# A change to a kernel

A Trainium2 kernel in raw Bass. Each change is traced through the code before it is run; then its result is given, and at the end why.

## The inputs

From the reference program:

~~~python
kernel_name = 'mk_adj_resnorm_d2_adj_64_b86e5b'
_drawn_inputs = setup_inputs
def setup_inputs(seed: int = 0):
    np.random.seed(seed)
    _w = jnp.asarray
    def _rec_inputs():
        import jax
        import jax.numpy as jnp
        _gk = jax.random.key(seed)
        x = -9.806e-05 + 1 * jax.random.normal(jax.random.fold_in(_gk, 1), (8192, 64), jnp.float32)
        _a = jax.random.bernoulli(jax.random.fold_in(_gk, 2), 0.00195312, (8192, 8192))
        adj = _a.astype(jnp.int32)
        return x, adj
    x, adj = _rec_inputs()
    def _L0_gnn_setup():
        import jax, jax.numpy as jnp
        import numpy as np
        ALPHA = 0.2
        NEG_BIG = -9000000000000000.0
        key = jax.random.key(seed)
        k1, k2, k3, k4, k5 = jax.random.split(key, 5)
        N, M, F_in, F_out = (8192, 8192, 64, 64)
        item_embs = jax.random.normal(k1, (N, F_in), dtype=jnp.float32)
        entity_embs = jax.random.normal(k2, (M, F_in), dtype=jnp.float32)
        adj = jax.random.randint(k3, (N, M), 0, 2, dtype=jnp.int32)
        W = jax.random.normal(k4, (F_in, F_out), dtype=jnp.float32)
        a = jax.random.normal(k5, (2 * F_out, 1), dtype=jnp.float32)
        return {'item_embs': item_embs, 'entity_embs': entity_embs, 'adj': adj, 'W': W, 'a': a}
    _L0_gnn_all = _L0_gnn_setup()
    _L0_gnn_in = {k: v for k, v in _L0_gnn_all.items() if k in ('entity_embs', 'W', 'a', )}
    del _L0_gnn_all
    def _L1_gnn_setup():
        import jax, jax.numpy as jnp
        import numpy as np
        N = 20000
        F = 64
        O = 64
        key = jax.random.key(seed)
        k1, k2, k3 = jax.random.split(key, 3)
        x = jax.random.normal(k1, (N, F), dtype=jnp.float32)
        adj = jax.random.randint(k2, (N, N), 0, 2, dtype=jnp.int32)
        stdv = float(np.sqrt(6.0 / (2 * F + O)))
        weight = jax.random.uniform(k3, (2 * F, O), dtype=jnp.float32, minval=-stdv, maxval=stdv)
        bias = jnp.zeros((O,), dtype=jnp.float32)
        return {'x': x, 'adj': adj, 'weight': weight, 'bias': bias}
    _L1_gnn_all = _L1_gnn_setup()
    _L1_gnn_in = {k: v for k, v in _L1_gnn_all.items() if k in ('weight', 'bias', )}
    del _L1_gnn_all
    return {
        "x": x,
        "adj": adj,
        "L0_gnn_entity_embs": _L0_gnn_in["entity_embs"],
        "L0_gnn_W": _L0_gnn_in["W"],
        "L0_gnn_a": _L0_gnn_in["a"],
        "L1_gnn_weight": _L1_gnn_in["weight"],
        "L1_gnn_bias": _L1_gnn_in["bias"],
    }
def setup_inputs(seed=0):
    import zlib
    import numpy as np
    out = dict(_drawn_inputs(seed))
    spreads = {'L1_gnn_bias': (0.0, 0.1)}
    factors = {}
    for name, (base, spread) in spreads.items():
        noise = np.random.default_rng([zlib.crc32(name.encode()), seed]).standard_normal(out[name].shape)
        drawn = base * np.exp(spread * noise) if base else spread * noise
        out[name] = jnp.asarray(drawn.astype(out[name].dtype))
    for name, factor in factors.items():
        out[name] = (out[name] * factor).astype(out[name].dtype)
    return out
~~~

## The kernel

This version passes the check below. Parts that the changes do not touch are left out, as marked.

~~~python
from contextlib import ExitStack
import concourse.bass as bass
from concourse import mybir
F32 = mybir.dt.float32
BF16 = mybir.dt.bfloat16
F16 = mybir.dt.float16
I16 = mybir.dt.int16
I32 = mybir.dt.int32
FP8 = mybir.dt.float8e4
ALU = mybir.AluOpType
ACT = mybir.ActivationFunctionType
AX = mybir.AxisListType
RMAX = bass.bass_isa.ReduceOp.max
P = 128
N = 8192
F = 64
TILES = N // P
IB = 1024
BLOCKS = N // IB
IT = IB // P
PAIR = 2
PAIRS = 4
OCT = PAIR * PAIRS
UNIT = 32
OPU = UNIT // OCT
OPB = TILES // OCT
OCTS = BLOCKS * OPB
RING = 6
PW = PAIR * IB
FE = F + 1
XW = 2 * F + 2
XU = 2 * F + 1
BIG = float(2 ** 17)
SLOPE = 0.2
REST = 1.0 - SLOPE
CODES = 32760.0
LO = 2048.0
EPS = 1e-5
FREE = 2
HALF = 512
def gnn_program(nc, x_t, adj_t, ent_t, w_t, a_col, wt1, bias1, out):
    s_row = nc.dram_tensor("s_row", (TILES, P), F32, kind="Internal").ap()
    edges = nc.dram_tensor("edges", (OCTS * PAIRS, P, PW // 2), I16, kind="Internal").ap()
    x16_d = nc.dram_tensor("x16_d", (BLOCKS, P, IT * XW), F16, kind="Internal").ap()
    x1_d = nc.dram_tensor("x1_d", (BLOCKS, P, IT * F), F32, kind="Internal").ap()
    ctx = ExitStack()
    with ctx:
        def sb(name, shape, dt):
            return ctx.enter_context(nc.sbuf_tensor(name, shape, dt))
        def sem(name):
            return ctx.enter_context(nc.semaphore(name))
        off = sb("off", [P, RING * OCT * IB], BF16)
# ... lines 53 to 56 left out
        prob = sb("prob", [P, 2, IB], F32)
        ent = sb("ent", [P, TILES, FE], F32)
        s_bc = sb("s_bc", [P, 2 * IB], F32)
        rows = sb("rows", [3, 2, IB], BF16)
# ... lines 61 to 63 left out
        t_hi = sb("t_hi", [P, TILES], F32)
        ident = sb("ident", [P, P], F32)
        ident16 = sb("ident16", [P, P], BF16)
        negbig = sb("negbig", [P, P], BF16)
        onesr = sb("onesr", [3, P], BF16)
# ... lines 69 to 73 left out
        mom = sb("mom", [P, 8, IT], F32)
# ... lines 75 to 79 left out
        maxes = sb("maxes", [P, 2, IT], F32)
        decay = sb("decay", [P, IT], F32)
        acc0 = sb("acc0", [P, IT, FE], F32)
        acc1 = sb("acc1", [P, IT, FE], F32)
        xblk = sb("xblk", [P, IT, F], F32)
        ya = sb("ya", [P, IT, F], F32)
        yb = sb("yb", [P, IT, F], F32)
# ... lines 87 to 93 left out
        e_all = off[:, 2 * TILES * F:4 * TILES * F].bitcast(F32).rearrange("p (t f) -> p t f", f=F)
        tmp = off[:, 4 * TILES * F:6 * TILES * F].bitcast(F32).rearrange("p (t f) -> p t f", f=F)
        EW = OCT * IB
        edge2 = off[:, 0:OPB * EW // 2].bitcast(FP8).rearrange("p (v n) -> p v n", v=OPB)
        x16_all = adjb[:, 0:3, :].rearrange("p a b -> p (a b)")[:, 0:TILES * XW // 2].bitcast(F16)\
            .rearrange("p (b t w) -> p b t w", b=BLOCKS, t=IT)
        bestf = cand[:, :].bitcast(F32)
        agg = ent[:, 0:18, :].rearrange("p a b -> p (a b)")[:, 0:9 * XU].rearrange("p (t w) -> p t w", t=9)
        nx = prob[:, 0, :].rearrange("p (t w) -> p t w", t=IT)
        nxT = prob[:, 1, :]
        ps = ctx.enter_context(nc.psum_tensor("ps", [P, 8, HALF], F32))
        score = [ps[:, 2 * n:2 * n + 2, :].rearrange("p a b -> p (a b)") for n in range(2)]
        sums = ps[:, 4:6, 0:4 * FE].rearrange("p a (t w) -> p a t w", t=4)
        sums_flat = ps[:, 4:6, 0:4 * FE]
        turn = ps[:, 6:8, :].rearrange("p a (t w) -> p (a t) w", w=P)
        turn16 = ps[0:3 * IT, 6, 0:HALF].bitcast(BF16)[:, 0:P]
        agg_ps = [ps[:, 3 * n:3 * n + 3, 0:3 * XU] for n in range(2)]
# ... lines 111 to 121 left out
        sbc_ld = sem("sbc_ld")
# ... lines 123 to 129 left out
        oct_done = sem("oct_done")
# ... lines 131 to 133 left out
        epi_a = sem("epi_a")
# ... lines 135 to 140 left out
        rows_ld = sem("rows_ld")
        rows_due = sem("rows_due")
        shift_in = sem("shift_in")
        decay_in = sem("decay_in")
        relu_in = sem("relu_in")
        score_in = sem("score_in")
        prob_in = sem("prob_in")
        sums_free = sem("sums_free")
        xblk_ld = sem("xblk_ld")
        elu_in = sem("elu_in")
        elu_out = sem("elu_out")
        var_in = sem("var_in")
# ... lines 153 to 155 left out
        x1_st = sem("x1_st")
        x1_free = sem("x1_free")
        e2_ld = [sem(f"e2_ld{v}") for v in range(OPB)]
        x2_ld = [sem(f"x2_ld{b}") for b in range(BLOCKS)]
        e2_used = sem("e2_used")
        agg_free = sem("agg_free")
        nx_ld = sem("nx_ld")
        nx_in = sem("nx_in")
        nx_x_in = sem("nx_x_in")
# ... lines 165 to 168 left out
        out_st = sem("out_st")
        block = ctx.enter_context(nc.Block())
        def whole(ap):
            return ap.rearrange("a p n -> (a p) n")
        def over_f(ap):
            return ap.unsqueeze(2).to_broadcast([P, IT, F])
        def over_t(ap):
            return ap.unsqueeze(1).to_broadcast([P, IT, F])
        def pair_of(o, k):
            return off[:, bass.ds((o % RING) * (OCT * IB) + k * PW, PW)]
        def edge_load(sp, b, v):
            sp.dma_start(edge2[:, v, :].bitcast(I16).rearrange("p (k n) -> p k n", k=PAIRS),
                         edges[bass.ds(b * (OPB * PAIRS) + v * PAIRS, PAIRS)]
                         .rearrange("k p n -> p k n")).then_inc(e2_ld[v], 16)
        @block.sync
        def _(sp):
            sp.dma_start(e_all, ent_t.rearrange("p (t f) -> p t f", f=F)).then_inc(ld_in, 16)
            sp.dma_start(w_s[:], w_t).then_inc(ld_in, 16)
            sp.dma_start(a_s[:], a_col).then_inc(ld_in, 16)
# ... lines 188 to 201 left out
            for k in range(PAIRS):
                sp.wait_ge(pair_done, (OCTS - 1) * PAIRS + k + 1)
                sp.dma_start(edges[(OCTS - 1) * PAIRS + k], edge[:, k, :].bitcast(I16)).then_inc(edge_st[k], 16)
            for b in range(BLOCKS):
                if b == BLOCKS - 1:
                    sp.wait_ge(oct_done, OCTS)
                    for k in range(PAIRS):
                        sp.wait_ge(edge_st[k], 16 * OCTS)
                    for v in range(OPB):
                        edge_load(sp, 0, v)
                sp.wait_ge(x16_st, 16 * (b + 1))
                sp.dma_start(x16_all[:, b], x16_d[b].rearrange("p (t w) -> p t w", t=IT)).then_inc(x2_ld[b], 16)
            with sp.Fori(1, BLOCKS) as b:
                for v in range(OPB):
                    sp.wait_ge(e2_used, (b - 1) * OPB + (v + 1))
                    edge_load(sp, b, v)
        @block.gpsimd
        def _(pool):
# ... lines 220 to 258 left out
            def block_of(b, more):
                load_rows(b, 0)
                if more:
                    pool.wait_ge(sbc_ld, b * 16 + 16)
                    pool.wait_ge(oct_done, b * OPB)
                    load_s(b + 1)
                load_rows(b, 1)
                finish_x1(b - 1)
                load_x(b)
            with pool.Fori(1, BLOCKS - 1) as b:
                block_of(b, True)
            block_of(BLOCKS - 1, False)
            finish_x1(BLOCKS - 1)
            pool.wait_ge(x1_st, 16 * BLOCKS)
            for b in range(BLOCKS):
                pool.wait_ge(var_in, BLOCKS + b + 1)
                pool.tensor_tensor(mom[:, 7, :], mom[:, 6, :], half[:, :], ALU.pow).then_inc(var_out, 1)
        @block.vector
        def _(dve):
            V = nc.vector
            at = [0]
            def link(ins, sem_, base=0):
                at[0] += 1
                ins.then_inc(sem_, 1)
                dve.wait_ge(sem_, base + at[0])
            V.memset(a_bc[:].rearrange("p a b -> p (a b)"), 1.0).then_inc(prep, 1)
            V.memset(onesr[:], 1.0).then_inc(prep, 1)
            V.memset(ones[:], 1.0).then_inc(prep, 1)
            V.memset(ent[:, :, F:FE], 1.0).then_inc(prep, 1)
            V.memset(x16[:, :, 2 * F:2 * F + 1], 1.0).then_inc(prep, 1)
            V.memset(x16[:, :, 2 * F + 1:XW], 0.0).then_inc(prep, 1)
            V.memset(sums_flat, 0.0).then_inc(sums_free, 1)
            at[0] = 6
            dve.wait_ge(pool_c, 3)
            V.tensor_scalar(negbig[:], ident[:], -BIG, None, ALU.mult).then_inc(prep, 1)
            V.tensor_copy(ident16[:], ident[:]).then_inc(prep, 1)
            at[0] = 8
            dve.wait_ge(prep, 8)
# ... lines 297 to 302 left out
            def over_tiles(ap):
                return ap.unsqueeze(1).to_broadcast([P, TILES, F])
# ... lines 305 to 323 left out
            link(V.tensor_scalar(t_hi[:], t_lo[:], REST, None, ALU.mult), prep)
            V.tensor_scalar(t_lo[:], t_lo[:], SLOPE, None, ALU.mult).then_inc(const_in, 1)
            dve.wait_ge(pe_prep, 3)
            link(V.tensor_scalar(mean_e[:], ps[:, 6, 2 * F:3 * F], 1.0 / N, None, ALU.mult), prep)
            def sweep_a(o, c, oo, ring_free=True, first=False):
                if ring_free:
                    dve.wait_ge(oct_done, o - (RING - 1))
                for k in range(PAIRS):
                    if not first:
                        dve.wait_ge(edge_st[k], o * 16)
                    dve.wait_ge(adj_ld[k], o * 16 + 16)
                    pair = pair_of(o, k)
                    V.tensor_scalar(pair, adjb[:, k, :], 0.0, None, ALU.is_le).then_inc(off_in, 1)
                    V.tensor_scalar(edge[:, k, :], adjb[:, k, :], 1.0, None, ALU.is_equal,
                                    saturate=False).then_inc(pair_done, 1)
                    dve.wait_ge(off_in, o * PAIRS + (k + 1))
                    if not first or k:
                        dve.wait_ge(best_up, o * PAIRS + k)
                    for n in range(PAIR):
                        tile_off = off[:, bass.ds((o % RING) * (OCT * IB) + (k * PAIR + n) * IB, IB)]
                        jt = (c * OPU + oo) * OCT + (k * PAIR + n)
                        V.tensor_scalar(cand[:, n * IB:(n + 1) * IB], tile_off, 0.0,
                                        code[:, bass.ds(jt, 1)], ALU.is_equal, ALU.mult).then_inc(cand_in, 1)
                    dve.wait_ge(cand_in, o * OCT + (k + 1) * PAIR)
                    V.tensor_tensor(best[:], best[:], cand[:], ALU.max).then_inc(best_up, 1)
            STATS = 8
            def stats(b, c):
                u = 2 * b + c
                at[0] = 0
                def step(ins):
                    link(ins, stat_step, u * STATS)
                dve.wait_ge(best_up, (u + 1) * (OPU * PAIRS))
                V.tensor_tensor(bestf, best[:, 0:IB], best[:, IB:PW], ALU.max).then_inc(best_in, 1)
                dve.wait_ge(best_T, u + 1)
                step(V.tensor_reduce(stat[:, 0, :], turn, AX.X, ALU.max))
                step(V.tensor_scalar(stat[:, 1, :], stat[:, 0, :], small[:, 5:6], small[:, 7:8],
                                     ALU.mult, ALU.add))
                s_b = s_col[:, bass.ds(b * IT, IT)]
                step(V.tensor_tensor(stat[:, 2, :], stat[:, 1, :], s_b, ALU.add))
                step(V.scalar_tensor_tensor(maxes[:, c, :], stat[:, 2, :], SLOPE, stat[:, 2, :],
                                            ALU.mult, ALU.max))
                step(V.scalar_tensor_tensor(stat[:, 3, :], s_b, SLOPE, maxes[:, c, :],
                                            ALU.mult, ALU.subtract))
                step(V.tensor_copy(parts[:, 0, :], stat[:, 3, :]))
                step(V.tensor_tensor(stat[:, 4, :], stat[:, 3, :], parts[:, 0, :], ALU.subtract))
                step(V.tensor_copy(parts[:, 1, :], stat[:, 4, :]))
                V.tensor_tensor(parts[:, 2, :], stat[:, 4, :], parts[:, 1, :], ALU.subtract).then_inc(parts_in, 1)
                if c == 1:
                    V.tensor_tensor(shift[:], maxes[:, 0, :], maxes[:, 1, :], ALU.subtract).then_inc(shift_in, 1)
                dve.wait_ge(parts_T, u + 1)
                if not (isinstance(u, int) and u == 0):
                    dve.wait_ge(rows_ld, u * 16)
                V.tensor_copy(partT[:, :], turn16).then_inc(partT_in, 1)
                assert at[0] == STATS
            def evac0(b):
                dve.wait_ge(oct_done, b * OPB + OPU)
                V.tensor_copy(acc0[:, :, :].rearrange("p (a t) w -> p a t w", a=2), sums).then_inc(epi_a, 1)
                dve.wait_ge(epi_a, b + 1)
                V.memset(sums_flat, 0.0).then_inc(sums_free, 1)
            EPI = 16
            def evac1(b, zero):
                at[0] = 0
                def step(ins):
                    link(ins, epi_step, b * EPI)
                dve.wait_ge(decay_in, b + 1)
                step(V.tensor_tensor(acc0[:, :, :], acc0[:, :, :],
                                     decay[:, :].unsqueeze(2).to_broadcast([P, IT, FE]), ALU.mult))
                dve.wait_ge(oct_done, b * OPB + OPB)
                step(V.tensor_tensor(acc1[:, :, :].rearrange("p (a t) w -> p a t w", a=2), sums,
                                     acc0[:, :, :].rearrange("p (a t) w -> p a t w", a=2), ALU.add))
                if zero:
                    V.memset(sums_flat, 0.0).then_inc(sums_free, 1)
                else:
                    for n in range(2):
                        dve.wait_ge(prob_in, BLOCKS * TILES + FREE)
                        V.memset(agg_ps[n], 0.0).then_inc(agg_free, 1)
                den = acc1[:, :, F:FE].rearrange("p t o -> p (t o)")
                step(V.tensor_scalar(mom[:, 0, :], den, 0.0, None, ALU.is_equal))
                step(V.tensor_tensor(mom[:, 1, :], den, mom[:, 0, :], ALU.add))
                step(V.reciprocal(mom[:, 2, :], mom[:, 1, :]))
                dve.wait_ge(x1_free, b + 1)
                step(V.tensor_tensor(ya[:], acc1[:, :, 0:F], over_f(mom[:, 2, :]), ALU.mult))
                step(V.tensor_tensor(yb[:], over_t(mean_e[:]), over_f(mom[:, 0, :]), ALU.mult))
                step(V.tensor_tensor(ya[:], ya[:], yb[:], ALU.add))
                dve.wait_ge(xblk_ld, b * 16 + 16)
                step(V.tensor_tensor(ya[:], ya[:], xblk[:], ALU.add))
                V.tensor_scalar(yb[:], ya[:], 0.0, None, ALU.min).then_inc(elu_in, 1)
            def norm(step, b):
                step(V.tensor_reduce(mom[:, 3, :], ya[:], AX.X, ALU.add))
# ... lines 413 to 418 left out
            def layer0_end(b):
                at[0] = 9
                def step(ins):
                    link(ins, epi_step, b * EPI)
                dve.wait_ge(elu_out, b + 1)
                step(V.scalar_tensor_tensor(ya[:], ya[:], 0.0, yb[:], ALU.max, ALU.add))
                step(V.scalar_tensor_tensor(ya[:], ya[:], -1.0, xblk[:], ALU.add, ALU.add))
                norm(step, b)
                V.tensor_tensor(ya[:], ya[:], over_f(mom[:, 7, :]), ALU.mult).then_inc(epi_b, 1)
                dve.wait_ge(epi_b, b * 3 + 1)
                V.tensor_copy(x16[:, :, 0:F], ya[:]).then_inc(epi_b, 1)
                dve.wait_ge(epi_b, b * 3 + 2)
                V.tensor_tensor(yb[:], ya[:], x16[:, :, 0:F], ALU.subtract).then_inc(epi_b, 1)
                dve.wait_ge(epi_b, b * 3 + 3)
                V.tensor_scalar(x16[:, :, F:2 * F], yb[:], LO, None, ALU.mult).then_inc(x16_in, 1)
                assert at[0] == EPI
            def clear_best(b):
                V.memset(best[:].bitcast(I32), 0).then_inc(best_clear, 1)
                dve.wait_ge(best_clear, b + 1)
# ... lines 438 to 442 left out
            for oo in range(OPU):
                sweep_a(OPU + oo, 1, oo, OPU + oo >= RING)
            stats(0, 1)
            def block_of(b):
                clear_best(b)
                sweep_a(b * OPB, 0, 0, True)
                evac0(b - 1)
                with dve.Fori(1, OPU) as oo:
                    sweep_a(b * OPB + oo, 0, oo, True)
                stats(b, 0)
                sweep_a(b * OPB + OPU, 1, 0, True)
                evac1(b - 1, True)
                with dve.Fori(1, OPU) as oo:
                    sweep_a(b * OPB + OPU + oo, 1, oo, True)
                stats(b, 1)
                layer0_end(b - 1)
            with dve.Fori(1, BLOCKS) as b:
                block_of(b)
            last = BLOCKS - 1
            evac0(last)
            evac1(last, False)
            layer0_end(last)
            FIN = 10
            def layer1_end(b, n, more):
                at[0] = 0
                def step(ins):
                    link(ins, fin_step, b * FIN)
                dve.wait_ge(e2_used, (b + 1) * OPB)
                step(V.tensor_copy(agg.rearrange("p (a t) w -> p a (t w)", a=3), agg_ps[n]))
                if more:
                    V.memset(agg_ps[n], 0.0).then_inc(agg_free, 1)
                step(V.reciprocal(mom[:, 0, :], agg[:, 0:IT, 2 * F:XU].rearrange("p t o -> p (t o)")))
                if b == 0:
                    dve.wait_ge(x1_st, 16 * BLOCKS)
                else:
                    dve.wait_ge(out_st, b * 16)
                step(V.scalar_tensor_tensor(ya[:], agg[:, 0:IT, F:2 * F], 1.0 / LO, agg[:, 0:IT, 0:F],
                                            ALU.mult, ALU.add))
                V.tensor_tensor(nx[:, :, 0:F], ya[:], over_f(mom[:, 0, :]), ALU.mult).then_inc(nx_in, 1)
                dve.wait_ge(y_ps, b + 1)
                step(V.tensor_tensor(ya[:], ps[:, 6, :].rearrange("p (t f) -> p t f", f=F), xblk[:], ALU.add))
                step(V.tensor_tensor(ya[:], ya[:], over_t(bias_s[:]), ALU.add))
                norm(step, b + BLOCKS)
                V.tensor_tensor(ya[:], ya[:], over_f(mom[:, 7, :]), ALU.mult).then_inc(out_in, 1)
                assert at[0] == FIN
            dve.wait_ge(ld_w, 32)
            for b in range(BLOCKS):
                layer1_end(b, b % 2, b + 2 < BLOCKS)
        @block.scalar
        def _(act):
            A = nc.scalar
            def octet(b, c, oo):
                o = b * OPB + (c * OPU + oo)
                srow = s_bc[:, bass.ds((b % 2) * IB, IB)]
                def relu(t):
                    jt = (c * OPU + oo) * OCT + t
                    act.wait_ge(prob_in, o * OCT + (t + 1))
                    A.activation(score[t % 2], srow, ACT.Relu, scale=REST,
                                 bias=t_hi[:, bass.ds(jt, 1)]).then_inc(relu_in, 1)
                relu(0)
                for t in range(OCT):
                    if t + 1 < OCT:
                        relu(t + 1)
                    jt = (c * OPU + oo) * OCT + t
                    act.wait_ge(score_in, o * OCT + (t + 1))
                    A.activation(prob[:, t % 2, :], score[t % 2], ACT.Exp,
                                 bias=t_lo[:, bass.ds(jt, 1)]).then_inc(prob_in, 1)
            def exp_decay(b):
                act.wait_ge(shift_in, b + 1)
                A.activation(decay[:], shift[:], ACT.Exp).then_inc(decay_in, 1)
            def exp_elu(b):
                act.wait_ge(elu_in, b + 1)
                A.activation(yb[:], yb[:], ACT.Exp).then_inc(elu_out, 1)
            def block_of(b, elu):
                act.wait_ge(sbc_ld, b * 16 + 16)
                with act.Fori(0, OPU // 2) as oo:
                    octet(b, 0, oo)
                if elu:
                    exp_elu(b - 1)
                with act.Fori(OPU // 2, OPU) as oo:
                    octet(b, 0, oo)
                exp_decay(b)
                with act.Fori(0, OPU) as oo:
                    octet(b, 1, oo)
            act.sem_inc(prob_in, FREE)
            act.wait_ge(const_in, 3)
            act.wait_ge(pe_prep, 4)
            block_of(0, False)
            with act.Fori(1, BLOCKS) as b:
                block_of(b, True)
            exp_elu(BLOCKS - 1)
            act.wait_ge(x1_st, 16 * BLOCKS)
            for b in range(BLOCKS):
                if b:
                    act.wait_ge(out_in, b)
                    act.dma_start(out[b - 1], ya[:].rearrange("p t f -> p (t f)")).then_inc(out_st, 16)
                act.dma_start(xblk[:].rearrange("p t f -> p (t f)"), x1_d[b]).then_inc(nx_ld, 16)
                act.wait_ge(nx_ld, 16 * (b + 1))
                A.copy(nx[:, :, F:2 * F], xblk[:]).then_inc(nx_x_in, 1)
                act.wait_ge(nx_T, b + 1)
                A.copy(nxT, turn.rearrange("p t w -> p (t w)")).then_inc(nxT_in, 1)
            act.wait_ge(out_in, BLOCKS)
            act.dma_start(out[BLOCKS - 1], ya[:].rearrange("p t f -> p (t f)")).then_inc(out_st, 16)
            act.wait_ge(out_st, 16 * BLOCKS)
        @block.tensor
        def _(pe):
            M = nc.tensor.matmul
# ... lines 550 to 564 left out
            def turn_best(u):
                pe.wait_ge(best_in, u + 1)
                for t in range(IT):
                    ins = nc.tensor.transpose(turn[:, t, :], bestf[:, t * P:(t + 1) * P], ident[:, :])
                ins.then_inc(best_T, 1)
            def turn_parts(u):
                pe.wait_ge(parts_in, u + 1)
                nc.tensor.transpose(turn16, parts[:, :, :].rearrange("p k t -> p (k t)"),
                                    ident16[:, :]).then_inc(parts_T, 1)
            def octet(b, c, oo, then):
                o = b * OPB + (c * OPU + oo)
                def add(t):
                    if t == 0:
                        pe.wait_ge(rows_ld, (2 * b + c) * 16 + 16)
                    pe.wait_ge(relu_in, o * OCT + (t + 1))
                    for h in range(2):
                        M(score[t % 2][:, h * HALF:(h + 1) * HALF], negbig[:, :],
                          off[:, bass.ds((o % RING) * (OCT * IB) + t * IB + h * HALF, HALF)],
                          start=False, stop=True, skip_group_check=True)
                    for h in range(2):
                        ins = M(score[t % 2][:, h * HALF:(h + 1) * HALF], onesr[:, :],
                                rows[:, c, h * HALF:(h + 1) * HALF], start=False, stop=True,
                                skip_group_check=True)
                    ins.then_inc(score_in, 1)
                def weigh(t):
                    if t == 0:
                        pe.wait_ge(sums_free, 2 * b + c + 1)
                    pe.wait_ge(prob_in, o * OCT + (t + 1 + FREE))
                    jt = (c * OPU + oo) * OCT + t
                    for n in range(IT):
                        ins = M(sums[:, n // 4, n % 4, :], prob[:, t % 2, n * P:(n + 1) * P],
                                ent[:, bass.ds(jt, 1), :].rearrange("p a w -> p (a w)"),
                                start=False, stop=True, skip_group_check=True)
                    if t == OCT - 1:
                        ins.then_inc(oct_done, 1)
                add(0)
                for t in range(OCT):
                    if t + 1 < OCT:
                        add(t + 1)
                    weigh(t)
                    if t in then:
                        then[t]()
            def unit(b, c, more):
                u = 2 * b + c
                with pe.Fori(0, OPU - 1) as oo:
                    octet(b, c, oo, {})
                octet(b, c, OPU - 1, {1: lambda: turn_best(u + 1), 4: lambda: turn_parts(u + 1)} if more else {})
            turn_best(0)
            turn_parts(0)
            with pe.Fori(0, BLOCKS - 1) as b:
                unit(b, 0, True)
                unit(b, 1, True)
            unit(BLOCKS - 1, 0, True)
            unit(BLOCKS - 1, 1, False)
            def edges_of(b, n, then):
                pe.wait_ge(agg_free, b + 1)
                for v in range(OPB):
                    pe.wait_ge(e2_ld[v], b * 16 + 16)
                    pe.wait_ge(x2_ld[v], 16)
                    for t in range(OCT):
                        for m in range(IT):
                            ins = M(agg_ps[n][:, m // 3, (m % 3) * XU:(m % 3 + 1) * XU],
                                    edge2[:, v, t * IB + m * P:t * IB + (m + 1) * P],
                                    x16_all[:, v, t, 0:XU], start=False, stop=True, skip_group_check=True)
                    ins.then_inc(e2_used, 1)
                    if v in then:
                        then[v]()
            def turn_nx(b):
                pe.wait_ge(nx_in, b + 1)
                pe.wait_ge(nx_x_in, b + 1)
                for m in range(IT):
                    ins = nc.tensor.transpose(turn[:, m, :], nx[:, m, :], ident[:, :])
                ins.then_inc(nx_T, 1)
            def apply_weight(b):
                pe.wait_ge(nxT_in, b + 1)
                for m in range(IT):
                    ins = M(ps[:, 6, m * F:(m + 1) * F], nxT[:, m * P:(m + 1) * P], wt_s[:, :],
                            start=True, stop=True)
                ins.then_inc(y_ps, 1)
            edges_of(0, 0, {})
            for b in range(1, BLOCKS):
                edges_of(b, b % 2, {3: lambda: turn_nx(b - 1), 5: lambda: apply_weight(b - 1)})
            turn_nx(BLOCKS - 1)
            apply_weight(BLOCKS - 1)
def kernel(x, adj, L0_gnn_entity_embs, L0_gnn_W, L0_gnn_a, L1_gnn_weight, L1_gnn_bias):
# ... lines 650 to 652 left out
    def tiled(a):
        return np.ascontiguousarray(np.asarray(a).reshape(TILES, P, F).transpose(1, 0, 2)).reshape(P, TILES * F)
# ... lines 655 to 665 left out
    args = [nc.dram_tensor(k, a.shape, mybir.dt.from_np(a.dtype), kind="ExternalInput").ap()
            for k, a in arrays.items()]
    out = nc.dram_tensor("out", (BLOCKS, P, IT * F), F32, kind="ExternalOutput").ap()
# ... lines 669 to 672 left out
~~~

## The check

Each version is built for the chip and then run in the instruction-level simulator with its race detector on. The run must end, and the outputs must be finite and agree with the reference within bounds. A version can fail by a data race, a semaphore race, a deadlock, NaN or inf, wrong values, a read of memory that it has not written, or a refusal by the build. The simulator fills memory that was never written with NaN and refuses most reads of bytes that still belong to an earlier tile. The race detector takes semaphore waits and drains, with what follows from them, as order. Queue order serves between TensorE's matmuls and transposes, except in the row-tile case below; on another engine it does not order a compute instruction's write after an earlier compute instruction's read, whatever the distance. It also counts as data races, when nothing orders them, two engines on one PSUM bank and 32-partition quadrant, reads included; two matmuls from different row tiles of one tiling mode into one bank and quadrant; and two Pool instructions in which different Q7 cores both read or both write the same 16 partitions, the cores being counted from each operand's start partition. A wait on an engine's compute instruction covers its earlier compute instructions. Most reads of SBUF or PSUM bytes last written under another tensor's name are refused, padding included.

## Change 1, to the kernel above

~~~diff
--- before.py
+++ after.py
@@ -80,7 +80,7 @@
         maxes = sb("maxes", [P, 2, IT], F32)
         decay = sb("decay", [P, IT], F32)
         acc0 = sb("acc0", [P, IT, FE], F32)
-        acc1 = sb("acc1", [P, IT, FE], F32)
+        accT = sb("accT", [FE, IB], F32)
         xblk = sb("xblk", [P, IT, F], F32)
         ya = sb("ya", [P, IT, F], F32)
         yb = sb("yb", [P, IT, F], F32)
@@ -94,7 +94,9 @@
         e_all = off[:, 2 * TILES * F:4 * TILES * F].bitcast(F32).rearrange("p (t f) -> p t f", f=F)
         tmp = off[:, 4 * TILES * F:6 * TILES * F].bitcast(F32).rearrange("p (t f) -> p t f", f=F)
         EW = OCT * IB
-        edge2 = off[:, 0:OPB * EW // 2].bitcast(FP8).rearrange("p (v n) -> p v n", v=OPB)
+        slot2 = [(OCTS - RING + v // 2) % RING for v in range(OPB)]
+        edge2 = [off[:, slot2[v] * EW + v % 2 * (EW // 2):slot2[v] * EW + (v % 2 + 1) * (EW // 2)].bitcast(FP8)
+                 for v in range(OPB)]
         x16_all = adjb[:, 0:3, :].rearrange("p a b -> p (a b)")[:, 0:TILES * XW // 2].bitcast(F16)\
             .rearrange("p (b t w) -> p b t w", b=BLOCKS, t=IT)
         bestf = cand[:, :].bitcast(F32)
@@ -103,8 +105,7 @@
         nxT = prob[:, 1, :]
         ps = ctx.enter_context(nc.psum_tensor("ps", [P, 8, HALF], F32))
         score = [ps[:, 2 * n:2 * n + 2, :].rearrange("p a b -> p (a b)") for n in range(2)]
-        sums = ps[:, 4:6, 0:4 * FE].rearrange("p a (t w) -> p a t w", t=4)
-        sums_flat = ps[:, 4:6, 0:4 * FE]
+        sums = ps[0:FE, 4:6, :].rearrange("p a b -> p (a b)")
         turn = ps[:, 6:8, :].rearrange("p a (t w) -> p (a t) w", w=P)
         turn16 = ps[0:3 * IT, 6, 0:HALF].bitcast(BF16)[:, 0:P]
         agg_ps = [ps[:, 3 * n:3 * n + 3, 0:3 * XU] for n in range(2)]
@@ -145,7 +146,8 @@
         relu_in = sem("relu_in")
         score_in = sem("score_in")
         prob_in = sem("prob_in")
-        sums_free = sem("sums_free")
+        acc_in = sem("acc_in")
+        acc_T = sem("acc_T")
         xblk_ld = sem("xblk_ld")
         elu_in = sem("elu_in")
         elu_out = sem("elu_out")
@@ -158,6 +160,7 @@
         e2_ld = [sem(f"e2_ld{v}") for v in range(OPB)]
         x2_ld = [sem(f"x2_ld{b}") for b in range(BLOCKS)]
         e2_used = sem("e2_used")
+        e2_seen = sem("e2_seen")
         agg_free = sem("agg_free")
         nx_ld = sem("nx_ld")
         nx_in = sem("nx_in")
@@ -177,7 +180,7 @@
         def pair_of(o, k):
             return off[:, bass.ds((o % RING) * (OCT * IB) + k * PW, PW)]
         def edge_load(sp, b, v):
-            sp.dma_start(edge2[:, v, :].bitcast(I16).rearrange("p (k n) -> p k n", k=PAIRS),
+            sp.dma_start(edge2[v].bitcast(I16).rearrange("p (k n) -> p k n", k=PAIRS),
                          edges[bass.ds(b * (OPB * PAIRS) + v * PAIRS, PAIRS)]
                          .rearrange("k p n -> p k n")).then_inc(e2_ld[v], 16)
         @block.sync
@@ -204,10 +207,10 @@
                 sp.dma_start(edges[(OCTS - 1) * PAIRS + k], edge[:, k, :].bitcast(I16)).then_inc(edge_st[k], 16)
             for b in range(BLOCKS):
                 if b == BLOCKS - 1:
-                    sp.wait_ge(oct_done, OCTS)
                     for k in range(PAIRS):
                         sp.wait_ge(edge_st[k], 16 * OCTS)
                     for v in range(OPB):
+                        sp.wait_ge(oct_done, OCTS - RING + v // 2 + 1)
                         edge_load(sp, 0, v)
                 sp.wait_ge(x16_st, 16 * (b + 1))
                 sp.dma_start(x16_all[:, b], x16_d[b].rearrange("p (t w) -> p t w", t=IT)).then_inc(x2_ld[b], 16)
@@ -270,8 +273,8 @@
             block_of(BLOCKS - 1, False)
             finish_x1(BLOCKS - 1)
             pool.wait_ge(x1_st, 16 * BLOCKS)
-            for b in range(BLOCKS):
-                pool.wait_ge(var_in, BLOCKS + b + 1)
+            with pool.Fori(0, BLOCKS) as b:
+                pool.wait_ge(var_in, b + (BLOCKS + 1))
                 pool.tensor_tensor(mom[:, 7, :], mom[:, 6, :], half[:, :], ALU.pow).then_inc(var_out, 1)
         @block.vector
         def _(dve):
@@ -287,7 +290,6 @@
             V.memset(ent[:, :, F:FE], 1.0).then_inc(prep, 1)
             V.memset(x16[:, :, 2 * F:2 * F + 1], 1.0).then_inc(prep, 1)
             V.memset(x16[:, :, 2 * F + 1:XW], 0.0).then_inc(prep, 1)
-            V.memset(sums_flat, 0.0).then_inc(sums_free, 1)
             at[0] = 6
             dve.wait_ge(pool_c, 3)
             V.tensor_scalar(negbig[:], ident[:], -BIG, None, ALU.mult).then_inc(prep, 1)
@@ -326,9 +328,9 @@
             dve.wait_ge(pe_prep, 3)
             link(V.tensor_scalar(mean_e[:], ps[:, 6, 2 * F:3 * F], 1.0 / N, None, ALU.mult), prep)
             def sweep_a(o, c, oo, ring_free=True, first=False):
-                if ring_free:
-                    dve.wait_ge(oct_done, o - (RING - 1))
                 for k in range(PAIRS):
+                    if ring_free:
+                        dve.wait_ge(score_in, (o - RING) * OCT + (k + 1) * PAIR)
                     if not first:
                         dve.wait_ge(edge_st[k], o * 16)
                     dve.wait_ge(adj_ld[k], o * 16 + 16)
@@ -376,33 +378,25 @@
                 V.tensor_copy(partT[:, :], turn16).then_inc(partT_in, 1)
                 assert at[0] == STATS
             def evac0(b):
-                dve.wait_ge(oct_done, b * OPB + OPU)
-                V.tensor_copy(acc0[:, :, :].rearrange("p (a t) w -> p a t w", a=2), sums).then_inc(epi_a, 1)
-                dve.wait_ge(epi_a, b + 1)
-                V.memset(sums_flat, 0.0).then_inc(sums_free, 1)
+                dve.wait_ge(acc_T, 2 * b + 1)
+                V.tensor_copy(acc0[:, :, :], turn[:, :, 0:FE]).then_inc(epi_a, 1)
             EPI = 16
-            def evac1(b, zero):
+            def evac1(b):
                 at[0] = 0
                 def step(ins):
                     link(ins, epi_step, b * EPI)
+                dve.wait_ge(epi_a, b + 1)
                 dve.wait_ge(decay_in, b + 1)
                 step(V.tensor_tensor(acc0[:, :, :], acc0[:, :, :],
                                      decay[:, :].unsqueeze(2).to_broadcast([P, IT, FE]), ALU.mult))
-                dve.wait_ge(oct_done, b * OPB + OPB)
-                step(V.tensor_tensor(acc1[:, :, :].rearrange("p (a t) w -> p a t w", a=2), sums,
-                                     acc0[:, :, :].rearrange("p (a t) w -> p a t w", a=2), ALU.add))
-                if zero:
-                    V.memset(sums_flat, 0.0).then_inc(sums_free, 1)
-                else:
-                    for n in range(2):
-                        dve.wait_ge(prob_in, BLOCKS * TILES + FREE)
-                        V.memset(agg_ps[n], 0.0).then_inc(agg_free, 1)
-                den = acc1[:, :, F:FE].rearrange("p t o -> p (t o)")
+                dve.wait_ge(acc_T, 2 * b + 2)
+                step(V.tensor_tensor(acc0[:, :, :], turn[:, :, 0:FE], acc0[:, :, :], ALU.add))
+                den = acc0[:, :, F:FE].rearrange("p t o -> p (t o)")
                 step(V.tensor_scalar(mom[:, 0, :], den, 0.0, None, ALU.is_equal))
                 step(V.tensor_tensor(mom[:, 1, :], den, mom[:, 0, :], ALU.add))
                 step(V.reciprocal(mom[:, 2, :], mom[:, 1, :]))
                 dve.wait_ge(x1_free, b + 1)
-                step(V.tensor_tensor(ya[:], acc1[:, :, 0:F], over_f(mom[:, 2, :]), ALU.mult))
+                step(V.tensor_tensor(ya[:], acc0[:, :, 0:F], over_f(mom[:, 2, :]), ALU.mult))
                 step(V.tensor_tensor(yb[:], over_t(mean_e[:]), over_f(mom[:, 0, :]), ALU.mult))
                 step(V.tensor_tensor(ya[:], ya[:], yb[:], ALU.add))
                 dve.wait_ge(xblk_ld, b * 16 + 16)
@@ -445,14 +439,16 @@
             stats(0, 1)
             def block_of(b):
                 clear_best(b)
-                sweep_a(b * OPB, 0, 0, True)
+                with dve.Fori(0, 2) as oo:
+                    sweep_a(b * OPB + oo, 0, oo, True)
                 evac0(b - 1)
-                with dve.Fori(1, OPU) as oo:
+                with dve.Fori(2, OPU) as oo:
                     sweep_a(b * OPB + oo, 0, oo, True)
                 stats(b, 0)
-                sweep_a(b * OPB + OPU, 1, 0, True)
-                evac1(b - 1, True)
-                with dve.Fori(1, OPU) as oo:
+                with dve.Fori(0, 2) as oo:
+                    sweep_a(b * OPB + OPU + oo, 1, oo, True)
+                evac1(b - 1)
+                with dve.Fori(2, OPU) as oo:
                     sweep_a(b * OPB + OPU + oo, 1, oo, True)
                 stats(b, 1)
                 layer0_end(b - 1)
@@ -460,19 +456,22 @@
                 block_of(b)
             last = BLOCKS - 1
             evac0(last)
-            evac1(last, False)
+            dve.wait_ge(prob_in, BLOCKS * TILES + FREE)
+            V.memset(agg_ps[0], 0.0).then_inc(agg_free, 1)
+            dve.wait_ge(acc_in, 2 * BLOCKS)
+            V.memset(agg_ps[1], 0.0).then_inc(agg_free, 1)
+            evac1(last)
             layer0_end(last)
             FIN = 10
-            def layer1_end(b, n, more):
+            def layer1_end(b, n, first=False):
                 at[0] = 0
                 def step(ins):
                     link(ins, fin_step, b * FIN)
                 dve.wait_ge(e2_used, (b + 1) * OPB)
                 step(V.tensor_copy(agg.rearrange("p (a t) w -> p a (t w)", a=3), agg_ps[n]))
-                if more:
-                    V.memset(agg_ps[n], 0.0).then_inc(agg_free, 1)
+                V.memset(agg_ps[n], 0.0).then_inc(agg_free, 1)
                 step(V.reciprocal(mom[:, 0, :], agg[:, 0:IT, 2 * F:XU].rearrange("p t o -> p (t o)")))
-                if b == 0:
+                if first:
                     dve.wait_ge(x1_st, 16 * BLOCKS)
                 else:
                     dve.wait_ge(out_st, b * 16)
@@ -486,61 +485,87 @@
                 V.tensor_tensor(ya[:], ya[:], over_f(mom[:, 7, :]), ALU.mult).then_inc(out_in, 1)
                 assert at[0] == FIN
             dve.wait_ge(ld_w, 32)
-            for b in range(BLOCKS):
-                layer1_end(b, b % 2, b + 2 < BLOCKS)
+            layer1_end(0, 0, True)
+            layer1_end(1, 1)
+            with dve.Fori(1, BLOCKS // 2) as two:
+                for n in range(2):
+                    layer1_end(two * 2 + n, n)
         @block.scalar
         def _(act):
             A = nc.scalar
-            def octet(b, c, oo):
-                o = b * OPB + (c * OPU + oo)
-                srow = s_bc[:, bass.ds((b % 2) * IB, IB)]
-                def relu(t):
+            def relu(b, c, oo, t):
+                act.wait_ge(prob_in, (b * OPB + (c * OPU + oo)) * OCT + (t + 1))
+                jt = (c * OPU + oo) * OCT + t
+                A.activation(score[t % 2], s_bc[:, bass.ds((b % 2) * IB, IB)], ACT.Relu, scale=REST,
+                             bias=t_hi[:, bass.ds(jt, 1)]).then_inc(relu_in, 1)
+            def octet(b, c, oo, after, then):
+                for t in range(OCT):
+                    act.wait_ge(score_in, (b * OPB + (c * OPU + oo)) * OCT + (t + 1))
                     jt = (c * OPU + oo) * OCT + t
-                    act.wait_ge(prob_in, o * OCT + (t + 1))
-                    A.activation(score[t % 2], srow, ACT.Relu, scale=REST,
-                                 bias=t_hi[:, bass.ds(jt, 1)]).then_inc(relu_in, 1)
-                relu(0)
-                for t in range(OCT):
-                    if t + 1 < OCT:
-                        relu(t + 1)
-                    jt = (c * OPU + oo) * OCT + t
-                    act.wait_ge(score_in, o * OCT + (t + 1))
                     A.activation(prob[:, t % 2, :], score[t % 2], ACT.Exp,
                                  bias=t_lo[:, bass.ds(jt, 1)]).then_inc(prob_in, 1)
+                    if t in then:
+                        then[t]()
+                    if t + 2 < OCT:
+                        relu(b, c, oo, t + 2)
+                    elif after:
+                        if t + 2 == OCT and after[1] == 0 and c == 1:
+                            act.wait_ge(sbc_ld, after[0] * 16 + 16)
+                        relu(*after, t + 2 - OCT)
+            def evac(u):
+                act.wait_ge(oct_done, u * OPU + OPU)
+                if not (isinstance(u, int) and u == 0):
+                    act.wait_ge(acc_T, u)
+                A.copy(accT[:, :], sums).then_inc(acc_in, 1)
             def exp_decay(b):
                 act.wait_ge(shift_in, b + 1)
                 A.activation(decay[:], shift[:], ACT.Exp).then_inc(decay_in, 1)
             def exp_elu(b):
                 act.wait_ge(elu_in, b + 1)
                 A.activation(yb[:], yb[:], ACT.Exp).then_inc(elu_out, 1)
-            def block_of(b, elu):
-                act.wait_ge(sbc_ld, b * 16 + 16)
-                with act.Fori(0, OPU // 2) as oo:
-                    octet(b, 0, oo)
-                if elu:
-                    exp_elu(b - 1)
-                with act.Fori(OPU // 2, OPU) as oo:
-                    octet(b, 0, oo)
-                exp_decay(b)
-                with act.Fori(0, OPU) as oo:
-                    octet(b, 1, oo)
+            def unit(b, c, after):
+                u = 2 * b + c
+                if isinstance(u, int) and u == 0:
+                    octet(b, c, 0, (b, c, 1), {})
+                else:
+                    octet(b, c, 0, (b, c, 1), {0: lambda: evac(u - 1)})
+                with act.Fori(1, OPU - 1) as oo:
+                    octet(b, c, oo, (b, c, oo + 1), {})
+                if c == 1:
+                    octet(b, c, OPU - 1, after, {0: lambda: exp_decay(b)})
+                elif isinstance(b, int) and b == 0:
+                    octet(b, c, OPU - 1, after, {})
+                else:
+                    octet(b, c, OPU - 1, after, {0: lambda: exp_elu(b - 1)})
             act.sem_inc(prob_in, FREE)
             act.wait_ge(const_in, 3)
             act.wait_ge(pe_prep, 4)
-            block_of(0, False)
-            with act.Fori(1, BLOCKS) as b:
-                block_of(b, True)
-            exp_elu(BLOCKS - 1)
-            act.wait_ge(x1_st, 16 * BLOCKS)
-            for b in range(BLOCKS):
-                if b:
+            act.wait_ge(sbc_ld, 16)
+            last = BLOCKS - 1
+            relu(0, 0, 0, 0)
+            relu(0, 0, 0, 1)
+            unit(0, 0, (0, 1, 0))
+            with act.Fori(0, last) as b:
+                unit(b, 1, (b + 1, 0, 0))
+                unit(b + 1, 0, (b + 1, 1, 0))
+            unit(last, 1, None)
+            evac(2 * last + 1)
+            exp_elu(last)
+            def layer1(b, first=False):
+                if not first:
                     act.wait_ge(out_in, b)
-                    act.dma_start(out[b - 1], ya[:].rearrange("p t f -> p (t f)")).then_inc(out_st, 16)
-                act.dma_start(xblk[:].rearrange("p t f -> p (t f)"), x1_d[b]).then_inc(nx_ld, 16)
-                act.wait_ge(nx_ld, 16 * (b + 1))
+                    act.dma_start(whole(out[bass.ds(b - 1, 1)]), ya[:].rearrange("p t f -> p (t f)"))\
+                        .then_inc(out_st, 16)
+                act.dma_start(xblk[:].rearrange("p t f -> p (t f)"), whole(x1_d[bass.ds(b, 1)]))\
+                    .then_inc(nx_ld, 16)
+                act.wait_ge(nx_ld, b * 16 + 16)
                 A.copy(nx[:, :, F:2 * F], xblk[:]).then_inc(nx_x_in, 1)
                 act.wait_ge(nx_T, b + 1)
                 A.copy(nxT, turn.rearrange("p t w -> p (t w)")).then_inc(nxT_in, 1)
+            act.wait_ge(x1_st, 16 * BLOCKS)
+            layer1(0, True)
+            with act.Fori(1, BLOCKS) as b:
+                layer1(b)
             act.wait_ge(out_in, BLOCKS)
             act.dma_start(out[BLOCKS - 1], ya[:].rearrange("p t f -> p (t f)")).then_inc(out_st, 16)
             act.wait_ge(out_st, 16 * BLOCKS)
@@ -571,60 +596,77 @@
                 pe.wait_ge(parts_in, u + 1)
                 nc.tensor.transpose(turn16, parts[:, :, :].rearrange("p k t -> p (k t)"),
                                     ident16[:, :]).then_inc(parts_T, 1)
-            def octet(b, c, oo, then):
+            def turn_sums(u):
+                pe.wait_ge(acc_in, u + 1)
+                for t in range(IT):
+                    ins = nc.tensor.transpose(turn[:, t, 0:FE], accT[:, t * P:(t + 1) * P], ident[0:FE, 0:FE])
+                ins.then_inc(acc_T, 1)
+            def add(b, c, oo, t):
                 o = b * OPB + (c * OPU + oo)
-                def add(t):
-                    if t == 0:
-                        pe.wait_ge(rows_ld, (2 * b + c) * 16 + 16)
-                    pe.wait_ge(relu_in, o * OCT + (t + 1))
-                    for h in range(2):
-                        M(score[t % 2][:, h * HALF:(h + 1) * HALF], negbig[:, :],
-                          off[:, bass.ds((o % RING) * (OCT * IB) + t * IB + h * HALF, HALF)],
-                          start=False, stop=True, skip_group_check=True)
-                    for h in range(2):
-                        ins = M(score[t % 2][:, h * HALF:(h + 1) * HALF], onesr[:, :],
-                                rows[:, c, h * HALF:(h + 1) * HALF], start=False, stop=True,
-                                skip_group_check=True)
-                    ins.then_inc(score_in, 1)
-                def weigh(t):
-                    if t == 0:
-                        pe.wait_ge(sums_free, 2 * b + c + 1)
+                pe.wait_ge(relu_in, o * OCT + (t + 1))
+                for h in range(2):
+                    M(score[t % 2][:, h * HALF:(h + 1) * HALF], negbig[:, :],
+                      off[:, bass.ds((o % RING) * (OCT * IB) + t * IB + h * HALF, HALF)],
+                      start=False, stop=True, skip_group_check=True)
+                for h in range(2):
+                    ins = M(score[t % 2][:, h * HALF:(h + 1) * HALF], onesr[:, :],
+                            rows[:, c, h * HALF:(h + 1) * HALF], start=False, stop=True,
+                            skip_group_check=True)
+                ins.then_inc(score_in, 1)
+            def octet(b, c, oo, after, then, fresh=False):
+                o = b * OPB + (c * OPU + oo)
+                for t in range(OCT):
+                    if t + 1 < OCT:
+                        add(b, c, oo, t + 1)
+                    elif after:
+                        if oo is last_oo:
+                            pe.wait_ge(rows_ld, (2 * b + c) * 16 + 32)
+                        add(*after, 0)
+                    if fresh and t == 0 and not (isinstance(b, int) and 2 * b + c == 0):
+                        pe.wait_ge(acc_in, 2 * b + c)
                     pe.wait_ge(prob_in, o * OCT + (t + 1 + FREE))
                     jt = (c * OPU + oo) * OCT + t
-                    for n in range(IT):
-                        ins = M(sums[:, n // 4, n % 4, :], prob[:, t % 2, n * P:(n + 1) * P],
-                                ent[:, bass.ds(jt, 1), :].rearrange("p a w -> p (a w)"),
-                                start=False, stop=True, skip_group_check=True)
+                    for h in range(2):
+                        ins = M(sums[:, h * HALF:(h + 1) * HALF],
+                                ent[:, jt, :], prob[:, t % 2, h * HALF:(h + 1) * HALF],
+                                start=fresh and t == 0, stop=True, skip_group_check=True)
                     if t == OCT - 1:
                         ins.then_inc(oct_done, 1)
-                add(0)
-                for t in range(OCT):
-                    if t + 1 < OCT:
-                        add(t + 1)
-                    weigh(t)
                     if t in then:
                         then[t]()
-            def unit(b, c, more):
+            last_oo = OPU - 1
+            def unit(b, c, after):
                 u = 2 * b + c
-                with pe.Fori(0, OPU - 1) as oo:
-                    octet(b, c, oo, {})
-                octet(b, c, OPU - 1, {1: lambda: turn_best(u + 1), 4: lambda: turn_parts(u + 1)} if more else {})
+                first = isinstance(u, int) and u == 0
+                octet(b, c, 0, (b, c, 1), {} if first else {3: lambda: turn_sums(u - 1)}, fresh=True)
+                for oo in range(1, OPU - 1):
+                    octet(b, c, oo, (b, c, oo + 1), {})
+                octet(b, c, last_oo, after, {0: lambda: turn_best(u + 1), 4: lambda: turn_parts(u + 1)} if after else {})
             turn_best(0)
             turn_parts(0)
-            with pe.Fori(0, BLOCKS - 1) as b:
-                unit(b, 0, True)
-                unit(b, 1, True)
-            unit(BLOCKS - 1, 0, True)
-            unit(BLOCKS - 1, 1, False)
-            def edges_of(b, n, then):
+            last = BLOCKS - 1
+            for n in range(12):
+                M(turn[:, 4:8, :].rearrange("p t w -> p (t w)"), negbig[:, :], off[:, 0:HALF],
+                  start=True, stop=True, skip_group_check=True)
+            pe.wait_ge(rows_ld, 16)
+            add(0, 0, 0, 0)
+            unit(0, 0, (0, 1, 0))
+            with pe.Fori(0, last) as b:
+                unit(b, 1, (b + 1, 0, 0))
+                unit(b + 1, 0, (b + 1, 1, 0))
+            unit(last, 1, None)
+            turn_sums(2 * last + 1)
+            def edges_of(b, n, then, first=False):
                 pe.wait_ge(agg_free, b + 1)
                 for v in range(OPB):
                     pe.wait_ge(e2_ld[v], b * 16 + 16)
-                    pe.wait_ge(x2_ld[v], 16)
+                    pe.sem_inc(e2_seen, 1)
+                    if first:
+                        pe.wait_ge(x2_ld[v], 16)
                     for t in range(OCT):
                         for m in range(IT):
                             ins = M(agg_ps[n][:, m // 3, (m % 3) * XU:(m % 3 + 1) * XU],
-                                    edge2[:, v, t * IB + m * P:t * IB + (m + 1) * P],
+                                    edge2[v][:, t * IB + m * P:t * IB + (m + 1) * P],
                                     x16_all[:, v, t, 0:XU], start=False, stop=True, skip_group_check=True)
                     ins.then_inc(e2_used, 1)
                     if v in then:
@@ -641,9 +683,13 @@
                     ins = M(ps[:, 6, m * F:(m + 1) * F], nxT[:, m * P:(m + 1) * P], wt_s[:, :],
                             start=True, stop=True)
                 ins.then_inc(y_ps, 1)
-            edges_of(0, 0, {})
-            for b in range(1, BLOCKS):
-                edges_of(b, b % 2, {3: lambda: turn_nx(b - 1), 5: lambda: apply_weight(b - 1)})
+            def behind(b):
+                return {3: lambda: turn_nx(b), 5: lambda: apply_weight(b)}
+            edges_of(0, 0, {}, True)
+            with pe.Fori(0, BLOCKS // 2 - 1) as two:
+                edges_of(two * 2 + 1, 1, behind(two * 2))
+                edges_of(two * 2 + 2, 0, behind(two * 2 + 1))
+            edges_of(BLOCKS - 1, 1, behind(BLOCKS - 2))
             turn_nx(BLOCKS - 1)
             apply_weight(BLOCKS - 1)
 def kernel(x, adj, L0_gnn_entity_embs, L0_gnn_W, L0_gnn_a, L1_gnn_weight, L1_gnn_bias):
~~~

### Trace

1. Hunks in order.
- `acc1` gives way to `accT [65, 1024]`.
- `edge2` becomes 8 half-slot views of `off`.
- `sums` becomes `ps[0:65, 4:6]`, 1024 columns in banks 4 and 5.
- `sums_free` goes; `acc_in`, `acc_T` and `e2_seen` come.
- SP waits `oct_done` per edge load. Pool's last loop becomes a Fori.
- DVE drops the memsets of `sums`. `sweep_a` waits `score_in` per pair. `evac0` and `evac1` read `turn` (banks 6, 7).
- The aggregate memsets move, and layer 1 becomes loops.
- ACT runs its relus two ahead and evacuates `sums` in `evac(u)`.
- PE gains `turn_sums`, weighs with swapped operands and `start=fresh and t == 0`, issues `add` across octets, and warms up on bank 7.
- The hidden bodies of `load_rows`, `load_s`, `finish_x1`, `load_x` and `norm` are not guessed at.

2. Edge slots. OCTS=64, RING=6 and OPB=8, so `slot2` is 4,4,5,5,0,0,1,1. The waits are `oct_done` 59, 59, 60, 60, 61, 61, 62, 62. Octet 58 sits in slot 58%6=4 and octet 61 in slot 1, so every slot is finished by its load. This closes on `sp.wait_ge(oct_done, OCTS - RING + v // 2 + 1)`.

3. Ring reuse. Octet 6, pair 0 waits `score_in` 2: adds 0 and 1 of octet 0 are done, and they were the PE readers of that pair. The warm-up reads `off[:, 0:HALF]` before them on PE, so the same wait covers it. Its bytes were written by sweep 0, and PE has passed `parts_in` 1 in `turn_parts(0)`.

4. Accumulation bits. Each start matmul writes 65 partitions in one bank, clearing that bank on quadrants 0 to 2, as the Trainium skill's PSUM page says. Bank 4 and bank 5 get one each, and 31 or more adding matmuls follow. Scores live in banks 0 to 3, so their bits are untouched. The aggregate group in banks 3 to 5 starts on zeros, which are right with either bit state.

5. Operands. `ent[:, jt, :]` gives 65 stationary columns and `prob` 512 moving ones, which fit a bank. On PE `oo` is a Python integer, so `jt` is too. The transposes take `accT` on 65 partitions with `ident[0:FE, 0:FE]` and write `turn[:, t, 0:FE]`, 128 partitions by 65. `accT` is written by ACT before `acc_in`.

6. Score and prob. After exp t, ACT has `prob_in` = 8o+t+3, exactly what `relu(t+2)` asks. Exp t+2 overwrites `prob[:, t%2]`; it waits `score_in` for add(t+2), which PE issues after weigh(t). MATMULs complete in program order on the tensor engine, so the buffer is free.

7. Can PE and ACT lock? In unit u, octet 0, PE issues add(1), then waits `acc_in` u. ACT after exp 0 runs `evac(u-1)`, needing `oct_done` 4u and `acc_T` u-1, both earlier. PE then goes on. At u=1, `acc_T` is not asked for. No cycle here.

8. DVE against PE. In octet 4u+3, t=0, PE waits `best_in` u+2. DVE must finish octet 4u+7, which needs `score_in` through octet 4u+1: already done. For `evac1(b-1)`, `acc_T` 2b comes from unit 2b, octet 0. ACT's `exp_elu(b-1)` in octet 8b+3 waits for it; DVE reaches it after sweeping 8b+5, which needs the scores of octet 8b-1 only. These visible waits make progress.

9. Who protects `turn`? Its writers are `turn_best`, `turn_parts` and `turn_sums`.
   - `turn_sums(u-1)` after DVE's read for `turn_parts(u)`: `partT_in` precedes the rows load, and PE waits `rows_ld`. The Pool wait between is in the hidden `load_rows`.
   - `turn_best(2b+2)` after `evac0(b)` has read the sums: PE waits `best_in` 2b+3, from `stats(b+1, 0)`, issued by DVE after `evac0(b)`. Closed for b=0 and b=3.
   - `turn_best(2b+1)` after `evac1(b-1)`: `best_in` 2b+2 comes after it. Closed too.

10. Does the last trip have such a wait? `turn_sums(14)` is issued in `unit(7, 1)`, octet 60, t=3, and raises `acc_T` to 15. `evac0(7)` waits `acc_T` 15 and copies `turn[:, :, 0:FE]` to `acc0`. The unit has `after` None, so its `then` is `{}`: no `turn_best(16)`, hence no wait on `best_in`. PE's next write into `turn` is `turn_sums(15)`, guarded by `pe.wait_ge(acc_in, u + 1)`, value 16.

11. Could `acc_in` 16 imply the copy? It comes from ACT `evac(15)`, which waits `oct_done` 64 and `acc_T` 15. Both are PE's increments. ACT's last wait on DVE before it is `shift_in` 8, raised in `stats(7, 1)`; DVE runs `layer0_end(6)` after that and only then `evac0(7)`. The copy raises `epi_a` 8, whose printed waiter is DVE's own `evac1`. PE's other waits in octets 60 to 63 are `relu_in`, `prob_in` and `acc_in` 15, all from ACT. `agg_free` is waited for only in `edges_of`, after `turn_sums(15)`. No path runs from the copy to the write.

12. Bytes: the copy reads partitions 0 to 127, columns 0:65 of each 128-column group in banks 6 and 7; the transposes write the same ones. This is a write after a read between two engines with nothing between, and also an unordered pair on a bank and quadrant. Three octets of distance are time, not order.

13. The rest, briefly. `agg_ps[0]` is cleared after all `prob_in`, and `agg_ps[1]` after `acc_in` 16, so banks 3 to 5 are free. `acc0` is ordered by `epi_a` and the linked steps. The layer 1 counts agree: `agg_free` gets 10 increments and 8 are asked for. `e2_seen` has no waiter.

14. Weighing: the values would probably be right, since DVE normally copies long before octet 63 ends. The missing order between `evac0(last)` and `turn_sums(2 * last + 1)` holds on every schedule, and no deadlock or refusal was found earlier. The forecast is a data race on `turn` in the last block.

Verdict before the run: it fails with a data race (chance of passing: 8 in 100).

### Result

The version failed with a data race.

~~~text
PsumBankConflict: PSUM bank conflict (core 0): PE WRITE(ps) and the earlier DVE READ(ps) both use PSUM bank 6, partitions 0-31, and nothing orders them: the earlier instruction is DVE instruction #1665 and engine PE is only synchronized with DVE instructions through #1652.
Prior Instruction I-1833 : DVE TensorCopy wait:S[acc_T]>=15 out=[dt.float32@acc0_set:[[520, 128], [1, 520]]] in=[dt.float32@ps_set+3072:[[4096, 128], [128, 8], [1, 65]]]  update:S[epi_a]++1
Current Instruction I-5236 :  PE Matmult wait:S[acc_in]>=16 out=[dt.float32@ps_set+3072:[[4096, 128], [1, 65]]] in=[dt.float32@ident_set:[[128, 65], [1, 65]], dt.float32@accT_set:[[1024, 65], [1, 128]]] start_tensor_calc=True stop_tensor_calc=True is_transpose=True tile_size=(128, 128) tile_position=(0, 0) 
  Fil
~~~

## Trying a fix

Steps 10 to 12 found this fault. DVE I-1833 is `evac0(last)`, which waits `acc_T` 15; PE I-5236 is `turn_sums(2 * last + 1)`, which waits `acc_in` 16 and writes bank 6. PE must wait for `epi_a` 8, which the copy itself raises.

~~~diff
--- before.py
+++ after.py
@@ -656,4 +656,5 @@
                 unit(b + 1, 0, (b + 1, 1, 0))
             unit(last, 1, None)
+            pe.wait_ge(epi_a, BLOCKS)
             turn_sums(2 * last + 1)
             def edges_of(b, n, then, first=False):
~~~

`epi_a` is raised once per `evac0`, so 8 means that the last copy has finished reading banks 6 and 7. That copy needs only `acc_T` 15, which PE raised in octet 60, and DVE reaches it before its waits on `acc_in` 16 and `acc_T` 16, so no cycle appears. Earlier trips have `best_in` as cover, and layer 1 has `nx_in`. The remaining risk is a second fault behind this one, in the layer 1 loops or in left-out lines. Chance of passing: 86 in 100.

The patched version passed the check.

The run confirms that `pe.wait_ge(epi_a, BLOCKS)` orders the last copy before `turn_sums(2 * last + 1)`, and it ends, so the added wait closes no cycle; the patched version was not run on a chip. The patch cures the fault and keeps the whole change. The same wait on ACT before `evac(2 * last + 1)` would also order them, but holds back the evacuation too.

## Why change 1 failed

The deciding rule is the check's: two engines on one PSUM bank and quadrant need an order, reads included. The PSUM page of the Trainium skill says the same for bank × quadrant.

Before the change DVE read `sums` directly. PE's next use waited on `sums_free`, or on `agg_free` after the last block's `evac1`, and `turn` carried no sums.

A chip has the same missing order. If DVE is late, the read can collide (`PSUM_COLLISION`, wrong data) or pick up unit 15's sums. How often this would happen is not run.

The trace in hindsight. Steps 10 to 12 decided it. Two remarks are false, without effect. Step 9 names only `turn_best`, `turn_parts` and `turn_sums` as writers of `turn`; the warm-up matmuls write its bank 7, `turn_nx` writes both banks, and `apply_weight` writes bank 6, but none of them comes between `evac0(last)`'s wait on `acc_T` 15 and `turn_sums(2 * last + 1)` in PE's program. Step 7 says that at u=1 `acc_T` is not asked for, but there `evac` is called inside `act.Fori(0, last)`, so its argument is not a Python integer and the wait is emitted with value 0, which holds at once. Step 9 leaned partly on the left-out `load_rows` for the order before `turn_sums(u-1)`; the patched version passed with those lines as they were. Step 14's remark that values would probably be right is a guess, not run. The no-deadlock reading of steps 7 and 8 is borne out by the patched version, whose run ended.

To carry over. When a change makes a PSUM scratch area carry a further value, look at the last trip: if the wait that ordered the earlier trips belonged to work for the next unit, check that the final write is still ordered after the previous read, by a wait of its own or through a chain of others.
